# A change to a kernel

A Trainium2 kernel in raw Bass. Each change is traced through the code before it is run; then its result is given, and at the end why.

## The inputs

From the reference program:

~~~python
kernel_name = 'mk_xattn_seq_d1_seqx_r8_9db978'
~~~

The reference program's inputs, by name, type and shape:

~~~text
x: float32 [8, 56, 256]
ctx_2048: float32 [8, 1500, 256]
L0_xattn_ln1_scale: float32 [256]
L0_xattn_ln1_offset: float32 [256]
L0_xattn_wq1: float32 [256, 2048]
L0_xattn_bq1: float32 [2048]
L0_xattn_wk1: float32 [256, 2048]
L0_xattn_bk1: float32 [2048]
L0_xattn_wv1: float32 [256, 2048]
L0_xattn_bv1: float32 [2048]
L0_xattn_wo1: float32 [2048, 256]
L0_xattn_bo1: float32 [256]
L0_xattn_bias_k1: float32 [1, 1, 16, 128]
L0_xattn_bias_v1: float32 [1, 1, 16, 128]
L0_xattn_ln2_scale: float32 [256]
L0_xattn_ln2_offset: float32 [256]
L0_xattn_wq2: float32 [256, 2048]
L0_xattn_bq2: float32 [2048]
L0_xattn_wk2: float32 [256, 2048]
L0_xattn_bk2: float32 [2048]
L0_xattn_wv2: float32 [256, 2048]
L0_xattn_bv2: float32 [2048]
L0_xattn_wo2: float32 [2048, 256]
L0_xattn_bo2: float32 [256]
L0_xattn_bias_k2: float32 [1, 1, 16, 128]
L0_xattn_bias_v2: float32 [1, 1, 16, 128]
L0_xattn_ln_mlp_scale: float32 [256]
L0_xattn_ln_mlp_offset: float32 [256]
L0_xattn_w_fc1: float32 [256, 1024]
L0_xattn_b_fc1: float32 [1024]
L0_xattn_w_fc2: float32 [1024, 256]
L0_xattn_b_fc2: float32 [256]
~~~

## The kernel

This version passes the check below. Parts that the changes do not touch are left out, as marked.

~~~python
import concourse.bass as bass
from concourse import mybir
from contextlib import ExitStack
F32 = mybir.dt.float32
F32R = mybir.dt.float32r
ALU = mybir.AluOpType
ACT = mybir.ActivationFunctionType
X = mybir.AxisListType.X
ds = bass.ds
LAYERS, B, Q, D, H, K, T, F = 2, 8, 56, 256, 16, 128, 1500, 1024
P = 128
DC = D // P
ROWS = B * Q
RG = 4
RGP = ROWS // RG
FLAT = Q * H
TILES = FLAT // P
TQ = P // H
# ... lines 19 to 28 left out
GT = (4, 3)
# ... lines 30 to 32 left out
SUB_LAG, PV_LAG = 14, 17
FIRST_SUMS = {17: (), 18: (), 19: (0, 1), 20: (2, 3)}
AHEAD = 2
FIRST_WIDE = 18
# ... lines 37 to 43 stand in the diff
TURNED = GROUPS - 1
TURN_STEP = 7
NAT_W = 2 * D + 2
FT = F // P
QUADS = H // 4
JOBS = 2 * H
SCALE = float(K) ** -0.5
LN_EPS = 1e-5
HI, LO = 0, 1
TERMS = ((HI, HI), (HI, LO), (LO, HI))
COL_LN = 0
COL_BQ = COL_LN + 3 * 2 * DC
COL_BV = COL_BQ + LAYERS * H
COL_B1 = COL_BV + LAYERS * H
N_COLS = COL_B1 + FT
INIT = 4
LN_CHAIN = 5
EXTRA = 80
LAST_HEAD = (H - 1) * TQ
# ... lines 63 to 65 left out
def build(nc, x_rows, ctx_nat, ctx_tr, weights, cols, out_bias, head_rows, value_rows,
          ident_in, mask_in, pick_in, dk_rows, lb_flat, out):
    stack = ExitStack()
    with stack:
        place_at = [(nc.sbuf_base + 63) // 64 * 64]
        def sb(name, shape, dtype):
            size = 4
            for n in shape[1:]:
                size *= n
            at = place_at[0]
            place_at[0] += (size + 31) // 32 * 32
            return nc.alloc_sbuf_tensor_at(name, shape, dtype, offset=at)
        def sem(name):
            return stack.enter_context(nc.semaphore(name))
# ... lines 80 to 85 left out
        filler = sb("filler", [P, P], F32)
# ... lines 87 to 90 left out
        mx_part = sb("mx_part", [P, BLOCKS, GT[0] * BLOCKS], F32)
        mx_all = sb("mx_all", [P, GT[0] * BLOCKS], F32)
        g_cols = sb("g_cols", [P, DC, H], F32)
        g_parts = sb("g_parts", [P, 2, DC, H], F32R)
        cq = sb("cq", [H, LAYERS], F32)
        dv = sb("dv", [EXTRA, LAYERS, K], F32)
        mask = sb("mask", [EXTRA, H], F32)
        pick = sb("pick", [P, TQ, EXTRA], F32)
# ... lines 99 to 105 stand in the diff
        ln_r = sb("ln_r", [RGP, RG], F32)
        ln_b = sb("ln_b", [RGP, RG], F32)
        p80 = sb("p80", [EXTRA, ROWS], F32R)
        at_turn = place_at[0]
# ... lines 110 to 116 stand in the diff
        slots = [sb("slots0", [XT, NCT, GT[0] * P], F32)]
        at_slots1 = place_at[0]
        slots.append(sb("slots1", [XT, NCT, GT[1] * P], F32))
        at_qs = place_at[0]
        qs = [sb("qs0", [P, 2, DC, GT[0] * P], F32R)]
        at_qs1 = place_at[0]
        qs.append(sb("qs1", [P, 2, DC, GT[1] * P], F32R))
        at_max = place_at[0]
        t_max = [sb(f"t_max{h}", [P, GT[h] * P], F32) for h in range(HALVES)]
        pt = sb("pt", [XT, 2, RING, GT[0] * P], F32R)
# ... lines 127 to 173 left out
        QP_BANK = [[bank[5], bank[6]], [bank[7], bank[2]]]
        C_BANK = [bank[0], bank[1], bank[7], bank[2]]
        Y_BANK = [bank[3], bank[4], bank[6], bank[5]]
        zeroed, filled = sem("zeroed"), sem("filled")
        x_in = [sem(f"x_in{g}") for g in range(RG)]
        tables_in, consts_in, bo_in = sem("tables_in"), sem("consts_in"), sem("bo_in")
        setup_step = sem("setup_step")
        cq_step, cq_ready, dv_ready = sem("cq_step"), sem("cq_ready"), sem("dv_ready")
        nat_in, tr_in = sem("nat_in"), sem("tr_in")
        nat_hi, nat_lo, tr_hi, tr_lo = sem("nat_hi"), sem("nat_lo"), sem("tr_hi"), sem("tr_lo")
        w_in = [sem(f"w_in{u}") for u in range(4)]
        w_hi, w_lo, w_used = sem("w_hi"), sem("w_lo"), sem("w_used")
        hrow_in, vrow_in = sem("hrow_in"), sem("vrow_in")
# ... lines 187 to 193 stand in the diff
        qp_mm, qp_out = sem("qp_mm"), sem("qp_out")
        lb_mm, lb_rows_ready, lb_written = sem("lb_mm"), sem("lb_rows_ready"), sem("lb_written")
        slot_row_in = [sem(f"slot_row_in{h}") for h in range(HALVES)]
        max_row_in = [sem(f"max_row_in{h}") for h in range(HALVES)]
        qs_hi, qs_lo = sem("qs_hi"), sem("qs_lo")
        first_qs_hi, first_qs_lo = sem("first_qs_hi"), sem("first_qs_lo")
        most_qs_hi = sem("most_qs_hi")
        s_mm, copied, max_done = sem("s_mm"), sem("copied"), sem("max_done")
# ... lines 202 to 204 left out
        sub_done, exp_hi, exp_done = sem("sub_done"), sem("exp_hi"), sem("exp_done")
        pt_lo, pv_mm = sem("pt_lo"), sem("pv_mm")
        rden_ready, pn_ready = sem("rden_ready"), sem("pn_ready")
        on_act, on_dve = sem("on_act"), sem("on_dve")
        ot_mm, ot_out, ot_last = sem("ot_mm"), sem("ot_out"), sem("ot_last")
        turned, moved = sem("turned"), sem("moved")
        pn_picked = sem("pn_picked")
        dv80_step, p80_hi, p80_lo = sem("dv80_step"), sem("p80_hi"), sem("p80_lo")
        dvm_ready, oth_early, oth_hi, oth_lo = sem("dvm_ready"), sem("oth_early"), sem("oth_hi"), sem("oth_lo")
        oth_used = sem("oth_used")
        c_mm, c_hi, c_lo, g32_ready = sem("c_mm"), sem("c_hi"), sem("c_lo"), sem("g32_ready")
        y_mm, xb_ready, saved, x_ready = sem("y_mm"), sem("xb_ready"), sem("saved"), sem("x_ready")
        out_written = sem("out_written")
        settled = sem("settled")
        N_TABLES, N_CONSTS = 2, 2
        def settle(eng):
# ... lines 221 to 233 stand in the diff
                eng.sem_inc(counter, INIT)
        qt_tiles = qt[:].rearrange("p n c r -> p c n r")
        def head_rows_of(h):
            return qt[:].rearrange("p n c (h e) -> p c n h e", h=H, e=TQ)[:, :, :, ds(h, 1)].rearrange(
# ... lines 238 to 240 left out
        def by_tile(ap):
            return ap.rearrange("p c (n e) -> p c n e", e=TQ)
# ... lines 243 to 253 left out
        def as_f32(ap):
            return ap.bitcast(F32)
# ... lines 256 to 265 left out
        def scores(h, k, first=False):
# ... lines 267 to 272 left out
        def last_head(ap):
            return ap.rearrange("p c (n r) -> p c n r", r=P)[:, :, :, LAST_HEAD:P]
# ... lines 275 to 284 left out
        def _(sp):
# ... lines 286 to 292 left out
            def load_bias(m):
                sp.wait_ge(xb_ready, INIT + m * RG)
                sp.dma_start(bo[:], out_bias[m:m + 1, :].rearrange("a n -> (a n)").partition_broadcast(RGP)).then_inc(
# ... lines 296 to 304 left out
            def load_nat(batch, n, p):
                sp.wait_ge(nat_lo, INIT + n)
                settle(sp)
                sp.dma_start(nat_stage[:], ctx_nat[ds(batch, 1), ds(p, 1)].rearrange(
                    "a b t c d -> (a b t) c d")).then_inc(nat_in, 16)
            def load_tr(batch, n, p):
                sp.wait_ge(tr_lo, INIT + n)
# ... lines 312 to 321 left out
            sp.wait_ge(zeroed, INIT + 1)
# ... lines 323 to 328 left out
            for l in range(LAYERS):
# ... lines 330 to 334 left out
                for quad in range(QUADS - 1):
                    for u in range(4):
                        load_weight(l * JOBS + quad * 4 + (u + 4), u, l * H + quad * 4 + (u + 1))
                        head = quad * 4 + u
                        if l == 0 and head == 1:
                            load_nat(0, 0, 0)
                        if l == 0 and head - 4 in TR_HEADS[:2]:
                            load_tr(0, TR_HEADS.index(head - 4) + 1, TR_HEADS.index(head - 4) + 1)
                    if quad + 1 < QUADS - 1:
                        load_dk_rest(l, quad + 1)
# ... lines 345 to 351 stand in the diff
                    if not first:
                        sp.wait_ge(mt_turned, INIT + l * GROUPS + b * 2 + (h - 1))
                        settle(sp)
                    sp.dma_start(t_max[h][CT:XT, :], extra_row(b, h)).then_inc(max_row_in[h], 16)
                    if not first:
                        sp.wait_ge(pt_lo, INIT + l * LAYER_STEPS + b * STEPS + (h * NCT - STEPS + 1))
                        settle(sp)
# ... lines 359 to 372 left out
                def batch_loads(b, first, last):
# ... lines 374 to 395 left out
                    if not last:
                        load_nat(batch_at(l, b + 1), nat + PIECES, 0)
                        load_tr(batch_at(l, b + 1), tr + 3, 3)
                sp.wait_ge(lb_rows_ready, INIT + l + 1)
                sp.dma_start(lb_flat[l:l + 1, :].rearrange("a (n h e) -> (a h) n e", h=H, e=TQ),
                             lb_rows[:].rearrange("h (n e) -> h n e", e=TQ)).then_inc(lb_written, 16)
                sp.wait_ge(lb_written, l * 16 + 16)
# ... lines 403 to 408 stand in the diff
                    sp.dma_start(mask[:], mask_in).then_inc(consts_in, 16)
                    sp.dma_start(pick[:], pick_in).then_inc(consts_in, 16)
                batch_loads(0, True, False)
# ... lines 412 to 414 left out
                sp.wait_ge(pt_lo, INIT + l * LAYER_STEPS + (LAYER_STEPS - NCT))
                settle(sp)
# ... lines 417 to 433 left out
        def _(pool):
            def weight_lo(job, u):
                pool.wait_ge(w_hi, INIT + job + 1)
                settle(pool)
                nc.gpsimd.tensor_tensor(w[u][:, LO, :], w_raw[u][:], as_f32(w[u][:, HI, :]),
                                        ALU.subtract).then_inc(w_lo, 1)
            def nat_part_lo(n, p):
# ... lines 441 to 444 left out
                nc.gpsimd.tensor_tensor(lo_part, nat_stage[:], as_f32(hi_part), ALU.subtract).then_inc(nat_lo, 1)
            def tr_part_lo(n, p):
                hi_part, lo_part = piece_views(p)[2:]
                pool.wait_ge(tr_hi, INIT + n + 1)
                settle(pool)
                nc.gpsimd.tensor_tensor(lo_part, tr_stage[:], as_f32(hi_part), ALU.subtract).then_inc(tr_lo, 1)
            def split_q(b, h, half, n):
                src = qt_tiles[:, half, ds(b * TILES + h * GT[0], GT[h])]
                nc.gpsimd.tensor_copy(of_tiles(qs[h][:, HI, half]), src).then_inc(qs_hi, 1)
                pool.wait_ge(qs_hi, INIT + n + 1)
# ... lines 455 to 463 stand in the diff
            nc.gpsimd.memset(nat[96:P, 0, :], 0.0).then_inc(setup_step, 1)
            pool.wait_ge(setup_step, INIT + 2)
            settle(pool)
            nc.gpsimd.memset(nat[:, :, D:D + 2], 1.0).then_inc(setup_step, 1)
            pool.wait_ge(setup_step, INIT + 3)
            settle(pool)
# ... lines 470 to 475 stand in the diff
                weight_lo(u, u)
            pool.wait_ge(h_lo, INIT + DC)
            for u in range(2, 4):
                weight_lo(u, u)
            for l in range(LAYERS):
# ... lines 481 to 492 left out
                def weights_lo(b, i, h, c):
                    pool.wait_ge(exp_done, INIT + l * LAYER_STEPS + b * STEPS + (i + 1))
                    settle(pool)
                    nc.gpsimd.tensor_tensor(split_weights(h, LO, c), logits(h, c),
                                            as_f32(split_weights(h, HI, c)), ALU.subtract).then_inc(pt_lo, 1)
                def batch_steps(b, first, last):
                    pieces = l * KEPT + b * PIECES
                    for k in range(STEPS):
                        i, h, c = lagging(k, SUB_LAG)
                        if i >= 0 or not first:
                            weights_lo(b, i, h, c)
                        if k in SPLIT_SECOND:
                            half = SPLIT_SECOND.index(k)
# ... lines 506 to 514 stand in the diff
                            nat_part_lo(pieces + p, p)
                        if k in TR_STEPS and not last:
                            p = TR_STEPS.index(k)
                            tr_part_lo(pieces + PIECES + p, p)
                        if k + STEPS in TR_STEPS and not first:
                            p = TR_STEPS.index(k + STEPS)
# ... lines 521 to 534 left out
                pool.wait_ge(pt_lo, INIT + (l + 1) * LAYER_STEPS)
# ... lines 536 to 538 left out
                nc.gpsimd.tensor_copy(dv80[:], dv_l).then_inc(dv80_step, 1)
                pool.wait_ge(dv80_step, INIT + l * 2 + 1)
                settle(pool)
                nc.gpsimd.tensor_tensor(dv80[32:64], dv_l[32:64], as_f32(dv80[32:64]),
                                        ALU.subtract).then_inc(dv80_step, 1)
                pool.wait_ge(dv80_step, INIT + l * 2 + 2)
                def mask_values(h, u):
                    nc.gpsimd.tensor_tensor(dvm[u][:], as_f32(dv80[:]), mask[:, ds(h, 1)].to_broadcast([EXTRA, K]),
                                            ALU.mult).then_inc(dvm_ready, 1)
# ... lines 548 to 551 left out
                weight_lo(l * JOBS + (H + 1), 1)
                pool.wait_ge(oth_lo, INIT + l * H + 2)
                for u in range(2, 4):
                    weight_lo(l * JOBS + (H + u), u)
                with pool.Fori(0, QUADS - 1) as quad:
                    for u in range(4):
                        weight_lo(l * JOBS + quad * 4 + (H + 4 + u), u)
                        pool.wait_ge(c_mm, INIT + l * H + quad * 4 + (u + 1))
                        settle(pool)
# ... lines 561 to 566 stand in the diff
                    weight_lo((l + 1) * JOBS + u, u)
            for u in range(4):
                weight_lo(LAYERS * JOBS + 4 + u, u)
        @block.tensor
        def _(pe):
            mm = nc.tensor.matmul
            def keep_busy(n):
                for _ in range(n):
                    mm(IDLE_BANK[:, 0:P], filler[:], filler[:], start=True, stop=True)
            def norm_transposes(m):
                for g in range(RG):
                    pe.wait_ge(xn_act if g % 2 else xn_dve, INIT + m * (RG // 2) + g // 2 + 1)
# ... lines 579 to 584 left out
            def first_blocks(m, job, banks, done):
# ... lines 586 to 588 left out
                pe.wait_ge(w_hi, INIT + job + 2)
                for c in range(DC):
                    pe.wait_ge(h_hi, INIT + m * DC + c + 1)
                    for u in range(2):
                        term(u, HI, HI, c)
                for u in range(2):
                    pe.wait_ge(w_lo, INIT + job + u + 1)
# ... lines 596 to 607 left out
            def project(out_bank, u, job, moving, ready, more):
                pe.wait_ge(w_hi, INIT + job + 1)
                for a, m in TERMS:
                    if (a, m) == (LO, HI):
                        pe.wait_ge(w_lo, INIT + job + 1)
# ... lines 613 to 619 left out
            def queries(u, n, job):
                pe.wait_ge(q_lo, INIT + n - 3)
                project(Q_BANK[u][:, 0:ROWS], u, job, lambda m, c: ht[:, m, c, :], None, False).then_inc(q_mm, 1)
            def carried_queries(u, n):
# ... lines 624 to 627 left out
                pe.wait_ge(qp_out, INIT + 2 * (n - 1))
                pe.wait_ge(q_hi, INIT + n + 1)
                for c in range(DC):
                    for a in (HI, LO):
                        term(a, HI, c)
                pe.wait_ge(q_lo, INIT + n + 1)
                for c in range(DC):
                    term(HI, LO, c).then_inc(qp_mm if c == 0 else w_used, 1)
            def score_chunk(h, c, k, first, first_of=None):
                R = GT[h] * P
                terms = [(half, a, m) for half in range(DC) for a, m in TERMS]
                if first_of is not None:
# ... lines 640 to 646 stand in the diff
            def context_of_high(h, c, j, out_bank):
                hi = split_weights(h, HI, c)[:, j * P:(j + 1) * P]
                mm(out_bank[:, 0:D + 2], hi, ctx_nat_hi(c), start=(c == 0), stop=False, skip_group_check=True)
                mm(out_bank[:, 0:D], hi, ctx_nat_lo(c), start=False, stop=False, skip_group_check=True)
            def context_of_low(h, c, j, out_bank):
                lo = split_weights(h, LO, c)[:, j * P:(j + 1) * P]
# ... lines 653 to 661 left out
            def head_context(u, n, job, extra):
                s = u % 2
                pe.wait_ge(c_lo, INIT + n - 3)
                if extra:
                    project(C_BANK[u][:, 0:ROWS], u, job, lambda m, c: oth[s][:, m, c, :],
                            ((oth_hi, INIT + n + 1), (oth_lo, INIT + n + 1)), True).then_inc(oth_used, 1)
                    pe.wait_ge(dvm_ready, INIT + n + 1)
                    mm(C_BANK[u][:, 0:ROWS], dvm[u][:], p80[:], start=False, stop=True).then_inc(c_mm, 1)
                else:
                    project(C_BANK[u][:, 0:ROWS], u, job, lambda m, c: ht[:, m, c, :], None, False).then_inc(c_mm, 1)
            def first_contexts(n, job):
# ... lines 673 to 677 left out
                for u in range(2):
                    pe.wait_ge(dvm_ready, INIT + n + u + 1)
                    mm(C_BANK[u][:, 0:ROWS], dvm[u][:], p80[:], start=False, stop=True).then_inc(c_mm, 1)
# ... lines 681 to 686 left out
            def output_rows(u, n, first):
# ... lines 688 to 693 left out
                last.then_inc(w_used, 1)
# ... lines 695 to 720 left out
            for l in range(LAYERS):
# ... lines 722 to 737 left out
                pe.wait_ge(saved, INIT + l * RG)
# ... lines 739 to 743 left out
                def group_contexts(b, i, h, c, out_banks, tail_exp):
                    if h == 0 and c % PCT == 0:
                        pe.wait_ge(nat_lo, INIT + l * KEPT + b * PIECES + (i // STEPS) * PIECES + c // PCT + 1)
                    order = (3, 0, 1, 2) if h == 0 else range(GT[h])
                    if tail_exp is not None:
                        pe.wait_ge(exp_hi, INIT + l * SUB_LAG + tail_exp + 1)
                    else:
                        pe.wait_ge(pt_lo, INIT + l * LAYER_STEPS + b * STEPS + (i + 1))
                    for j in order:
                        if c == 0 and j == 3:
                            pe.wait_ge(on_dve, INIT + l * (3 * B) + b * 3 + (i // STEPS) * 3 - 1)
                        elif c == 0 and out_banks is O_LAST and j < 2:
                            pe.wait_ge(copied, INIT + (l + 1) * LAYER_STEPS)
                        elif c == 0 and out_banks is O_LAST:
                            pe.wait_ge(on_act, INIT + (l + 1) * (2 * GROUPS) - 3)
                        elif c == 0 and j in (0, 2):
                            pe.wait_ge(on_act, INIT + l * (2 * GROUPS) + b * 4 + (i // NCT) * 2 + j // 2 - 1)
# ... lines 761 to 765 left out
                    if tail_exp is not None:
                        pe.wait_ge(pt_lo, INIT + l * LAYER_STEPS + b * STEPS + (i + 1))
# ... lines 768 to 770 left out
                def batch_steps(b, first, tail):
                    for k in range(PV_LAG if tail else STEPS):
                        h, c = divmod(k, NCT)
                        before = (b - 1 if h == 0 else b, 1 - h)
# ... lines 775 to 780 stand in the diff
                                pe.wait_ge(qs_lo, INIT + l * (2 * GROUPS - 2) + b * 4 + 2 * h)
                            if h == 0 and c % PCT == 0:
                                pe.wait_ge(tr_lo, INIT + l * KEPT + b * PIECES + c // PCT + 1)
# ... lines 784 to 793 left out
                pe.wait_ge(on_act, INIT + (l + 1) * (2 * GROUPS) - 2)
                pe.wait_ge(on_dve, INIT + (l + 1) * (3 * B) - 1)
                residual(l)
                pe.wait_ge(on_act, INIT + (l + 1) * (2 * GROUPS) - 1)
                pe.wait_ge(on_dve, INIT + (l + 1) * (3 * B))
                context_transposes(0, 2, OT_BANK)
                pe.wait_ge(on_act, INIT + (l + 1) * (2 * GROUPS))
# ... lines 801 to 817 left out
            pe.wait_ge(c_lo, INIT + LAYERS * H - 2)
            first_blocks(LAYERS, LAYERS * JOBS, C_BANK, c_mm)
            output_quad(LAYERS * H, LAYERS * JOBS, False, True, False)
            output_quad(LAYERS * H + 4, LAYERS * JOBS + 4, False, False, True)
        @block.scalar
        def _(act):
            go = nc.scalar.activation
            def weight_hi(job, u, n_raw):
# ... lines 826 to 834 stand in the diff
                    go(xn[:, g, :], Y_BANK[g][0:RGP, 0:D] if m else xres[:, g, :], ACT.Identity,
                       bias=ln_b[:, g:g + 1], scale=ln_r[:, g:g + 1]).then_inc(xn_act, 1)
            def norm(m):
                at = m * (2 * DC) + COL_LN
                act.wait_ge(xt_mm, INIT + m * DC + DC)
                go(ht[:, HI, 0, :], LN_BANK[0][:, 0:ROWS], ACT.Identity, bias=col[:, ds(at + DC, 1)],
                   scale=col[:, ds(at, 1)]).then_inc(h_hi, 1)
                act.wait_ge(h32_ready, INIT + m * DC + 1)
                go(ht[:, HI, 1, :], ht32[:, 1, :], ACT.Copy).then_inc(h_hi, 1)
            for g in range(2, RG):
                act.dma_start(xres[:, g], x_rows[:, g]).then_inc(x_in[g], 16)
# ... lines 846 to 861 stand in the diff
                first_at = batch_at(l, 0) * TILES
                def query_hi(u, h):
# ... lines 864 to 869 stand in the diff
                        if not (last_quad and u == 3):
                            query_hi((u + 1) % 4, quad * 4 + (u + 1))
                        if u == 0:
                            weight_hi(l * JOBS + quad * 4 + 3, 3, l * 8 + quad)
                        elif not last_quad:
                            weight_hi(l * JOBS + quad * 4 + (u + 3), u - 1, l * 8 + quad + 1)
                        if last_quad and u == 3:
                            act.wait_ge(qp_out, INIT + l * (2 * H) + 2 * (H - 1))
                            act.wait_ge(gp_used, INIT + (l + 1) * H)
                            for half in range(DC):
# ... lines 880 to 898 stand in the diff
                    rounded = go(split_weights(h, HI, c), logits(h, c), ACT.Exp)
                    if tail:
                        rounded.then_inc(exp_hi, 1)
                    go(logits(h, c), logits(h, c), ACT.Exp).then_inc(exp_done, 1)
                def normalized(b, h, out_banks):
                    act.wait_ge(rden_ready, INIT + l * GROUPS + b * 2 + (h + 1))
                    act.wait_ge(turned, INIT + l * TURNED + b * 2 + h)
                    for j in range(0, GT[h], 2):
                        go(on[:, j], out_banks[j][:, 0:D + 2], ACT.Copy,
                           scale=rden[:, ds(batch_at(l, b) * TILES + (h * GT[0] + j), 1)]).then_inc(on_act, 1)
                def copy_first(n):
# ... lines 910 to 916 left out
                    go(slot(h, c), scores(h, n, True), ACT.Copy).then_inc(copied, 1)
                def batch_steps(b, first, tail):
                    for k in range(PV_LAG if tail else STEPS):
# ... lines 920 to 933 left out
                        if not first and not tail:
# ... lines 935 to 938 left out
                            go(slot(h, c), scores(h, k), ACT.Copy).then_inc(copied, 1)
# ... lines 940 to 947 left out
                for s in range(2):
                    go(by_tile(oth[s][:, HI])[:, :, early], head_rows_of(s)[:, :, early],
                       ACT.Copy).then_inc(oth_early, 1)
# ... lines 951 to 955 left out
                go(qt_tiles[:, :, last_at - GT[1]:last_at - 1],
                   OT_BANK[:, 0:DC * 2 * P].rearrange("p (c n r) -> p c n r", c=DC, r=P), ACT.Copy).then_inc(ot_out, 1)
                act.wait_ge(ot_out, INIT + l + 1)
                act.wait_ge(ot_last, INIT + l + 1)
                act.wait_ge(moved, INIT + (l + 1) * (TURNED * MOVES * 16))
                for s in range(2):
                    go(by_tile(oth[s][:, HI])[:, :, late], head_rows_of(s)[:, :, late],
                       ACT.Copy).then_inc(oth_hi, 1)
                act.wait_ge(pn_picked, INIT + l + 1)
                go(p80[:].rearrange("p (t e) -> p t e", e=TQ), PICK_BANK[0:EXTRA, 0:ROWS].rearrange(
                    "p (e t) -> p t e", e=TQ), ACT.Copy).then_inc(p80_hi, 1)
                def context_hi(h, s, free):
                    act.wait_ge(oth_used, INIT + free)
                    go(by_tile(oth[s][:, HI]), head_rows_of(h), ACT.Copy).then_inc(oth_hi, 1)
                def head_context(u, h):
                    act.wait_ge(c_mm, INIT + l * H + h + 1)
                    go(cs[u][:, HI, :], C_BANK[u][:, 0:ROWS], ACT.Identity,
                       bias=col[:, ds(l * H + h + COL_BV, 1)]).then_inc(c_hi, 1)
# ... lines 974 to 976 left out
                def output_quad(quad, first_quad, last_quad):
                    for u in range(4):
                        if first_quad and u == 0:
                            weight_hi(l * JOBS + (H + 4), 0, l * 8 + 5)
                        if not (last_quad and u >= 2):
# ... lines 982 to 999 stand in the diff
                    go(xres[:, g, :], Y_BANK[g][0:RGP, 0:D], ACT.Copy).then_inc(saved, 1)
            def gelu(f):
                n = LAYERS * H + f
                act.wait_ge(c_mm, INIT + n + 1)
                act.wait_ge(c_lo, INIT + n - 1)
                go(g32[f % 2][:], C_BANK[f % 4][:, 0:ROWS], ACT.Gelu,
                   bias=col[:, COL_B1 + f:COL_B1 + f + 1]).then_inc(g32_ready, 1)
                act.wait_ge(g32_ready, INIT + f + 1)
                go(cs[f % 4][:, HI, :], g32[f % 2][:], ACT.Copy).then_inc(c_hi, 1)
# ... lines 1009 to 1013 left out
        def _(dve):
            V = nc.vector
            def rows_of(m, g):
                return Y_BANK[g][0:RGP, 0:D] if m else xres[:, g, :]
            def statistics(m, g):
                V.bn_stats(ln_stat[:, g, :], rows_of(m, g)).then_inc(ln_stats, 1)
            def aggregate(m, g):
                dve.wait_ge(ln_stats, INIT + m * RG + g + 1)
                V.bn_aggr(ln_mv[:, g, :], ln_stat[:, g, :]).then_inc(ln_aggr, 1)
            def norm(m, while_waiting):
# ... lines 1024 to 1031 stand in the diff
                dve.wait_ge(ln_chain, INIT + base + 3)
                V.scalar_tensor_tensor(ln_r[:], ln_u[:], 1.5, ln_y[:], ALU.add, ALU.mult).then_inc(ln_chain, 1)
                dve.wait_ge(ln_chain, INIT + base + 4)
                V.scalar_tensor_tensor(ln_b[:], ln_mv[:, :, 0], -1.0, ln_r[:], ALU.mult, ALU.mult).then_inc(ln_chain, 1)
# ... lines 1036 to 1042 stand in the diff
                    dve.wait_ge(xt_mm, INIT + m * DC + DC)
                    if c == 0:
                        dve.wait_ge(h_hi, INIT + m * DC + 1)
                    at = m * (2 * DC) + (COL_LN + c)
                    V.tensor_scalar(ht32[:, c, :], LN_BANK[c][:, 0:ROWS], col[:, ds(at, 1)], col[:, ds(at + DC, 1)],
                                    ALU.mult, ALU.add).then_inc(h32_ready, 1)
                dve.wait_ge(h32_ready, INIT + m * DC + DC)
                for c in range(DC):
                    dve.wait_ge(h_hi, INIT + m * DC + c + 1)
                    V.tensor_tensor(ht[:, LO, c, :], ht32[:, c, :], as_f32(ht[:, HI, c, :]),
                                    ALU.subtract).then_inc(h_lo, 1)
            def add_bias(m):
                dve.wait_ge(bo_in, m * 16 + 16)
                dve.wait_ge(saved, INIT + m * RG)
# ... lines 1057 to 1066 left out
            def rows_complete(n, jobs, g):
                if g < RG - 1:
                    dve.wait_ge(y_mm, INIT + n * (RG - 1) + g + 1)
                else:
                    dve.wait_ge(w_used, INIT + jobs)
# ... lines 1072 to 1078 left out
            def output_sum():
                dve.wait_ge(xb_ready, INIT + LAYERS * RG + RG)
                for g in range(RG):
                    rows_complete(LAYERS, LAYERS * JOBS + FT, g)
                    V.tensor_tensor(xres[:, g, :], Y_BANK[g][0:RGP, 0:D], xres[:, g, :], ALU.add).then_inc(x_ready, 1)
            def key_bias_product(m, h, u, n_raw, first):
# ... lines 1085 to 1087 left out
                V.tensor_tensor(g_prod[s][:], w_raw[u][:, 0:DC * K].rearrange("p (c k) -> p c k", c=DC),
                                dk.rearrange("p (a k) -> p a k", a=1).to_broadcast([P, DC, K]),
                                ALU.mult).then_inc(gp_ready, 1)
                dve.wait_ge(gp_ready, INIT + m * H + h + 1)
                V.tensor_reduce(g_cols[:, :, ds(h, 1)], g_prod[s][:], X, ALU.add).then_inc(gp_used, 1)
            def bias_differences():
                dve.wait_ge(hrow_in, 16)
                V.tensor_tensor(hdiff[:], hrow[:, 0], hrow[:, 1], ALU.subtract).then_inc(dk_ready, 1)
                dve.wait_ge(dk_ready, INIT + 1)
                V.tensor_tensor(hprod[:], hdiff[:], hrow[:, 2], ALU.mult).then_inc(cq_step, 1)
                dve.wait_ge(cq_step, INIT + 1)
                V.tensor_reduce(cq[:], hprod[:], X, ALU.add).then_inc(cq_ready, 1)
            def value_difference():
                dve.wait_ge(vrow_in, 3 * 16)
                V.tensor_tensor(dv[:], vrow[:, 0], vrow[:, 1], ALU.subtract).then_inc(dv_ready, 1)
            V.memset(filler[:], 0.0).then_inc(filled, 1)
# ... lines 1104 to 1108 left out
            norm(0, bias_differences)
            value_difference()
            for l in range(LAYERS):
                first_at = batch_at(l, 0) * TILES
                def query_lo(u, h):
                    dve.wait_ge(q_hi, INIT + l * H + h + 1)
                    V.scalar_tensor_tensor(qh[u][:, LO, :], Q_BANK[u][:, 0:ROWS], col[:, ds(l * H + h + COL_BQ, 1)],
                                           as_f32(qh[u][:, HI, :]), ALU.add, ALU.subtract).then_inc(q_lo, 1)
# ... lines 1117 to 1129 stand in the diff
                            key_bias_product(l, quad * 4 + (u + 2), (u + 2) % 4, l * 8 + quad + (u + 2) // 4, False)
                        if l == 0 and h in TR_HEADS:
                            tr_part_hi(TR_HEADS.index(h), TR_HEADS.index(h))
                        if l == 0 and h in NAT_HEADS:
                            nat_part_hi(NAT_HEADS.index(h), NAT_HEADS.index(h))
# ... lines 1135 to 1142 left out
                else:
                    query_lo(0, 0)
                    query_lo(1, 1)
                    query_quad(0, True, False)
                    with dve.Fori(1, QUADS - 1) as quad:
                        query_quad(quad, False, False)
                    query_quad(QUADS - 1, False, True)
                for half in range(DC):
# ... lines 1151 to 1159 stand in the diff
                dve.wait_ge(rows_set, INIT + (l + 1) * HALVES)
                dve.wait_ge(cq_ready, INIT + 1)
                V.tensor_scalar(lb_rows[:], LB_BANK[0:H, 0:ROWS], cq[:, ds(l, 1)], SCALE,
                                ALU.add, ALU.mult).then_inc(lb_rows_ready, 1)
                def shifted(b, i, h, c):
                    if c == 0:
                        dve.wait_ge(copied, INIT + l * LAYER_STEPS + b * STEPS + (i + NCT))
                        dve.wait_ge(slot_row_in[h], (l * B + b) * 16 + (i // STEPS + 1) * 16)
                        dve.wait_ge(shift_ready, INIT + l * GROUPS + b * 2 + (i // NCT + 1))
                    V.tensor_tensor(logits(h, c), logits(h, c), shift(h, c), ALU.subtract).then_inc(sub_done, 1)
                def chunk_max(b, k, h, c, first):
                    done = (l * GROUPS + b * 2 + h) * (NCT - 1)
                    from_copy = first and k != NCT - 1
                    if from_copy:
                        dve.wait_ge(copied, INIT + l * LAYER_STEPS + (k + 1))
                    else:
                        dve.wait_ge(s_mm, INIT + l * LAYER_STEPS + b * STEPS + (k + 1))
                    if c == 1:
                        dve.wait_ge(copied, INIT + l * LAYER_STEPS + b * STEPS + k)
# ... lines 1179 to 1213 left out
                def normalized(b, h, out_banks):
# ... lines 1215 to 1222 left out
                    for j in range(1, n, 2):
                        V.tensor_scalar(on[:, j], out_banks[j][:, 0:D + 2], rden[:, ds(batch_at(l, b) * TILES + (h * GT[0] + j), 1)],
                                        None, ALU.mult).then_inc(on_dve, 1)
                def extra_weights(b, h):
                    dve.wait_ge(on_act, INIT + l * (2 * GROUPS) + b * 4 + (2 * h + 2))
                    dve.wait_ge(on_dve, INIT + l * (3 * B) + b * 3 + (2 + h))
                    V.tensor_copy(pn_extra[:, tiles_of(batch_at(l, b), h)], on[:, 0:GT[h], D + 1]).then_inc(pn_ready, 1)
                def turn_context(b, h):
                    extra_weights(b, h)
                    dve.wait_ge(moved, INIT + (l * TURNED + b * 2 + h) * (MOVES * 16))
                    V.transpose(turn[:, 0:GT[h]], on[:, 0:GT[h], 0:D]).then_inc(turned, 1)
                def batch_steps(b, first, last, tail):
                    pieces = l * KEPT + b * PIECES
                    scored = INIT + l * LAYER_STEPS + b * STEPS
                    for k in range(PV_LAG if tail else STEPS):
# ... lines 1238 to 1252 left out
                        if c == 0 and ended:
                            turned_max(*ended)
                            gathered_max(*ended)
# ... lines 1256 to 1262 stand in the diff
                            dve.wait_ge(pv_mm, scored - STEPS + NCT + PCT * (p + 1))
                            nat_part_hi(pieces + p, p)
                        if k in TR_STEPS and not last:
                            p = TR_STEPS.index(k)
                            tr_part_hi(pieces + PIECES + p, p)
                        if k + STEPS in TR_STEPS and not first and not tail:
                            p = TR_STEPS.index(k + STEPS)
# ... lines 1270 to 1290 left out
                for s in range(2):
                    dve.wait_ge(oth_hi, INIT + l * H + s + 1)
                    V.tensor_tensor(by_tile(oth[s][:, LO])[:, :, late], head_rows_of(s)[:, :, late],
                                    by_tile(as_f32(oth[s][:, HI]))[:, :, late], ALU.subtract).then_inc(oth_lo, 1)
                def context_lo(h, s):
                    dve.wait_ge(oth_hi, INIT + l * H + h + 1)
                    V.tensor_tensor(by_tile(oth[s][:, LO]), head_rows_of(h), by_tile(as_f32(oth[s][:, HI])),
                                    ALU.subtract).then_inc(oth_lo, 1)
                def head_context(u, h):
                    dve.wait_ge(c_hi, INIT + l * H + h + 1)
                    V.scalar_tensor_tensor(cs[u][:, LO, :], C_BANK[u][:, 0:ROWS], col[:, ds(l * H + h + COL_BV, 1)],
                                           as_f32(cs[u][:, HI, :]), ALU.add, ALU.subtract).then_inc(c_lo, 1)
                dve.wait_ge(p80_hi, INIT + l + 1)
                p80_l = p80[64:EXTRA].rearrange("p (t e) -> p t e", e=TQ)
                V.tensor_tensor(p80_l, PICK_BANK[64:EXTRA, 0:ROWS].rearrange("p (e t) -> p t e", e=TQ),
                                as_f32(p80_l), ALU.subtract).then_inc(p80_lo, 1)
# ... lines 1307 to 1384 left out
~~~

## The check

Each version is built for the chip and then run in the instruction-level simulator with its race detector on. The run must end, and the outputs must be finite and agree with the reference within bounds. A version can fail by a data race, a semaphore race, a deadlock, NaN or inf, wrong values, a read of memory that it has not written, or a refusal by the build. The simulator fills memory that was never written with NaN and refuses most reads of bytes that still belong to an earlier tile. The race detector takes semaphore waits and drains, with what follows from them, as order. Queue order serves between TensorE's matmuls and transposes, except in the row-tile case below; on another engine it does not order a compute instruction's write after an earlier compute instruction's read, whatever the distance. It also counts as data races, when nothing orders them, two engines on one PSUM bank and 32-partition quadrant, reads included; two matmuls from different row tiles of one tiling mode into one bank and quadrant; and two Pool instructions in which different Q7 cores both read or both write the same 16 partitions, the cores being counted from each operand's start partition. A wait on an engine's compute instruction covers its earlier compute instructions. Most reads of SBUF or PSUM bytes last written under another tensor's name are refused, padding included.

## Change 1, to the kernel above

~~~diff
--- before.py
+++ after.py
@@ -37,7 +37,7 @@
 RING = 4
 NAT_STEPS = (9, 13, 17, 21)
 TR_STEPS = (18, 22, 26, 30)
-TR_HEADS, NAT_HEADS, FIRST_NAT = (2, 5, 9, 12), (7, 13), {2: 3, 3: 9}
+TR_HEADS, NAT_HEADS, FIRST_NAT = (2, 5, 9, 12), (7,), {1: 1, 2: 7, 3: 16}
 SPLIT_NEXT, SPLIT_SECOND = (12, 15), (0, 4)
 QUARTER, QUARTERS = 32, 4
 MOVES = QUARTERS * QUARTERS
@@ -99,7 +99,7 @@
         ln_stat = sb("ln_stat", [RGP, RG, 6], F32)
         ln_mv = sb("ln_mv", [RGP, RG, 2], F32)
         ln_v = sb("ln_v", [RGP, RG], F32)
-        eps = sb("eps", [RGP, 1], F32)
+        minus_half = sb("minus_half", [RGP, RG], F32)
         ln_y = sb("ln_y", [RGP, RG], F32)
         ln_t = sb("ln_t", [RGP, RG], F32)
         ln_u = sb("ln_u", [RGP, RG], F32)
@@ -110,7 +110,7 @@
         dk_first = sb("dk_first", [P, 4 * K], F32)
         g_prod = [sb(f"g_prod{s}", [P, DC, K], F32) for s in range(2)]
         assert place_at[0] - at_turn == GT[0] * D * 4
-        act_ready = sb("act_ready", [RGP, 1], F32)
+        act_ready = sb("act_ready", [P, 1], F32)
         N_TR, N_NAT = DC * 2 * T, NCT * NAT_W
         ctx = sb("ctx", [P, N_TR + N_NAT], F32R)
         at_slots0 = place_at[0]
@@ -187,7 +187,7 @@
         dk_ready, dk_written = sem("dk_ready"), sem("dk_written")
         dk_first_in, dk_rest_in = sem("dk_first_in"), sem("dk_rest_in")
         gp_ready, gp_used, g_split = sem("gp_ready"), sem("gp_used"), sem("g_split")
-        ln_stats, ln_aggr, ln_chain, ln_root = sem("ln_stats"), sem("ln_aggr"), sem("ln_chain"), sem("ln_root")
+        ln_stats, ln_aggr, ln_chain, ln_pow = sem("ln_stats"), sem("ln_aggr"), sem("ln_chain"), sem("ln_pow")
         xn_dve, xn_act, xt_mm = sem("xn_dve"), sem("xn_act"), sem("xt_mm")
         h32_ready, h_hi, h_lo = sem("h32_ready"), sem("h_hi"), sem("h_lo")
         q_mm, q_hi, q_lo = sem("q_mm"), sem("q_hi"), sem("q_lo")
@@ -221,13 +221,13 @@
             eng.sem_inc(settled, 1)
         started_by = {
             "pe": [w_used, xt_mm, q_mm, qp_mm, lb_mm, s_mm, pv_mm, ot_mm, pn_picked, oth_used, c_mm, y_mm],
-            "act": [saved, ln_root, xn_act, w_hi, h_hi, q_hi, qp_out, most_qs_hi, first_qs_hi, copied, exp_hi, exp_done, on_act, ot_out,
+            "act": [saved, xn_act, w_hi, h_hi, q_hi, qp_out, most_qs_hi, first_qs_hi, copied, exp_hi, exp_done, on_act, ot_out,
                     p80_hi, oth_early, oth_hi, c_hi, g32_ready],
             "dve": [filled, x_ready, ln_stats, ln_aggr, ln_chain, xn_dve, h32_ready, h_lo, dk_ready, cq_step, cq_ready,
                     dv_ready, gp_ready, gp_used, g_split, q_lo, first_qs_lo, lb_rows_ready, nat_hi, tr_hi, max_done,
                     mt_turned, mt_reduced, mt_gathered, max_spread, shift_ready, rows_set, sub_done, rden_ready, pn_ready, on_dve, ot_last, turned, moved, p80_lo,
                     oth_lo, c_lo, xb_ready],
-            "pool": [zeroed, setup_step, nat_lo, tr_lo, w_lo, qs_hi, qs_lo, pt_lo, dv80_step, dvm_ready],
+            "pool": [zeroed, setup_step, nat_lo, tr_lo, w_lo, ln_pow, qs_hi, qs_lo, pt_lo, dv80_step, dvm_ready],
         }
         def start(eng, name):
             for counter in started_by[name]:
@@ -345,7 +345,6 @@
                 if l == 0:
                     load_nat(0, 1, 1)
                     load_tr(0, PIECES - 1, PIECES - 1)
-                    load_nat(0, 2, 2)
                 def extra_row(b, h):
                     return lb_flat[l:l + 1, ds(batch_at(l, b) * FLAT + h * GT[0] * P, GT[h] * P)]
                 def load_extra(b, h, first):
@@ -403,6 +402,7 @@
                 for h in range(HALVES):
                     load_extra(0, h, True)
                 if l == 0:
+                    load_nat(0, 2, 2)
                     load_nat(0, 3, 3)
                 load_bias(l)
                 if l == 0:
@@ -455,9 +455,13 @@
                 settle(pool)
                 nc.gpsimd.tensor_tensor(of_tiles(qs[h][:, LO, half]), src, of_tiles(as_f32(qs[h][:, HI, half])),
                                         ALU.subtract).then_inc(qs_lo, 1)
+            def norm(m):
+                pool.wait_ge(ln_chain, INIT + m * LN_CHAIN + 1)
+                settle(pool)
+                nc.gpsimd.tensor_tensor(ln_y[:], ln_v[:], minus_half[:], ALU.pow).then_inc(ln_pow, 1)
             start(pool, "pool")
             nc.gpsimd.memset(vrow[:], 0.0).then_inc(zeroed, 1)
-            nc.gpsimd.memset(eps[:], LN_EPS).then_inc(setup_step, 1)
+            nc.gpsimd.memset(minus_half[:], -0.5).then_inc(setup_step, 1)
             nat = as_f32(ctx[:, N_TR:N_TR + N_NAT]).rearrange("p (t d) -> p t d", t=NCT)
             pool.wait_ge(setup_step, INIT + 1)
             settle(pool)
@@ -470,6 +474,7 @@
             nc.gpsimd.memset(nat[0:CT, :, D + 1], 0.0).then_inc(setup_step, 1)
             pool.wait_ge(setup_step, INIT + 4)
             settle(pool)
+            norm(0)
             pool.wait_ge(xn_dve, INIT + RG // 2)
             pool.wait_ge(xn_act, INIT + RG // 2)
             for u in range(2):
@@ -506,9 +511,12 @@
                             if half == 0:
                                 pool.wait_ge(s_mm, INIT + l * LAYER_STEPS + b * STEPS + 1)
                                 settle(pool)
+                                if first:
+                                    pool.wait_ge(qp_out, INIT + (l + 1) * (2 * H))
+                                    settle(pool)
                             split_q(batch_at(l, b), 1, half, l * (2 * GROUPS - 2) + b * 4 + half)
                         if l == 0 and first and k in FIRST_NAT.values():
-                            p = 2 + list(FIRST_NAT.values()).index(k)
+                            p = 1 + list(FIRST_NAT.values()).index(k)
                             nat_part_lo(p, p)
                         if k in NAT_STEPS and not first:
                             p = NAT_STEPS.index(k)
@@ -561,6 +569,7 @@
                         mask_values(quad * 4 + (u + 4), u)
                 for u in range(2):
                     weight_lo((l + 1) * JOBS + u, u)
+                norm(l + 1)
                 pool.wait_ge(xn_dve, INIT + (l + 2) * (RG // 2))
                 pool.wait_ge(xn_act, INIT + (l + 2) * (RG // 2))
                 for u in range(2, 4):
@@ -640,7 +649,7 @@
                     terms = [(half, a, m) for m in (HI, LO) for half in range(DC) for a in (HI, LO)[:2 - m]]
                 for half, a, m in terms:
                     if first_of is not None and (half, a) == (0, HI):
-                        pe.wait_ge(first_qs_lo if m else first_qs_hi, INIT + first_of + 1)
+                        pe.wait_ge(first_qs_lo if m else first_qs_hi, INIT + (first_of + 1) * DC)
                     last = mm(scores(h, k, first), ctx_tr_chunk(half, a, c), qs[h][:, m, half, 0:R],
                               start=(half, a, m) == terms[0], stop=(half, a, m) == terms[-1])
                 last.then_inc(s_mm, 1)
@@ -775,6 +784,8 @@
                         group = l * GROUPS + b * 2 + h
                         if not tail:
                             banks = len(FIRST_BANKS) if first and k < FIRST_WIDE else len(S_BANK)
+                            if first and k == 2:
+                                pe.wait_ge(qp_out, INIT + (l + 1) * (2 * H))
                             if not (first and k < banks):
                                 pe.wait_ge(copied, INIT + l * LAYER_STEPS + b * STEPS + (k + 1 - banks))
                             if c == 0 and not (first and h == 0):
@@ -826,9 +837,6 @@
                 act.wait_ge(w_in[u], n_raw * 16 + 16)
                 act.wait_ge(w_used, INIT + job - 3)
                 go(w[u][:, HI, :], w_raw[u][:], ACT.Copy).then_inc(w_hi, 1)
-            def root(m):
-                act.wait_ge(ln_aggr, INIT + m * RG + RG)
-                go(ln_y[:], ln_mv[:, :, 1], ACT.Abs_reciprocal_sqrt, bias=eps[:]).then_inc(ln_root, 1)
             def norm_rows(m):
                 act.wait_ge(ln_chain, INIT + m * LN_CHAIN + LN_CHAIN)
                 for g in range(1, RG, 2):
@@ -846,16 +854,13 @@
             for u in range(2):
                 act.dma_start(w_raw[u][:], weights[u]).then_inc(w_in[u], 16)
             start(act, "act")
-            act.wait_ge(setup_step, INIT + 1)
-            settle(act)
-            go(act_ready[:], eps[:], ACT.Abs_reciprocal_sqrt)
-            root(0)
+            act.wait_ge(filled, INIT + 1)
+            go(act_ready[:], filler[:, 0:1], ACT.Copy)
             for u in range(3):
                 act.wait_ge(w_in[u], 16)
                 go(w[u][:, HI, :], w_raw[u][:], ACT.Copy).then_inc(w_hi, 1)
-                if u == 0:
+                if u == 1:
                     norm_rows(0)
-                if u == 1:
                     act.wait_ge(tables_in, 16 * N_TABLES)
                     norm(0)
             for l in range(LAYERS):
@@ -864,6 +869,8 @@
                     act.wait_ge(q_mm, INIT + l * H + h + 1)
                     go(qh[u][:, HI, :], Q_BANK[u][:, 0:ROWS], ACT.Identity,
                        bias=col[:, ds(l * H + h + COL_BQ, 1)]).then_inc(q_hi, 1)
+                def last_query(u, c):
+                    return QP_BANK[u % 2][c][:, 0:ROWS].rearrange("p (n e) -> p n e", e=TQ)[:, first_at:first_at + GT[0]]
                 def query_quad(quad, last_quad):
                     for u in range(4):
                         h = quad * 4 + u
@@ -880,19 +887,21 @@
                                 go(most_heads(qs[0][:, HI, half]), qt_tiles[:, half, first_at:first_at + GT[0], 0:LAST_HEAD],
                                    ACT.Copy).then_inc(most_qs_hi, 1)
                         act.wait_ge(qp_mm, INIT + l * H + h + 1)
+                        if last_quad and u == 3:
+                            for c in range(DC):
+                                if c == 1:
+                                    act.wait_ge(w_used, INIT + l * JOBS + h + 1)
+                                go(last_head(qs[0][:, HI])[:, c], last_query(u, c), ACT.Copy, scale=SCALE).then_inc(first_qs_hi, 1)
+                            act.wait_ge(first_qs_lo, INIT + (l + 1) * DC)
                         for c in range(DC):
                             if c == 1:
                                 act.wait_ge(w_used, INIT + l * JOBS + h + 1)
                             go(head_rows_of(h)[:, c], QP_BANK[u % 2][c][:, 0:ROWS].rearrange("p (n e) -> p n e", e=TQ),
                                ACT.Copy, scale=SCALE).then_inc(qp_out, 1)
-                        if last_quad and u == 1:
-                            go(act_ready[:], eps[:], ACT.Exp)
                 query_hi(0, 0)
                 with act.Fori(0, QUADS - 1) as quad:
                     query_quad(quad, False)
                 query_quad(QUADS - 1, True)
-                act.wait_ge(qp_out, INIT + (l + 1) * (2 * H))
-                go(last_head(qs[0][:, HI]), qt_tiles[:, :, first_at:first_at + GT[0], LAST_HEAD:P], ACT.Copy).then_inc(first_qs_hi, 1)
                 def weights_hi(b, i, h, c, tail=False):
                     act.wait_ge(sub_done, INIT + l * LAYER_STEPS + b * STEPS + (i + 1))
                     act.wait_ge(pv_mm, INIT + l * LAYER_STEPS + b * STEPS + (i + 1 - RING))
@@ -982,18 +991,13 @@
                             head_context((u + 2) % 4, quad * 4 + (u + 2))
                         if not last_quad:
                             context_hi(quad * 4 + (u + 4), u % 2, l * H + quad * 4 + (u + 3))
-                        if not (first_quad and u == 0) and not (last_quad and u == 3):
+                        if not (first_quad and u == 0) and not (last_quad and u == 3 and l + 1 < LAYERS):
                             weight_hi(l * JOBS + quad * 4 + (H + 4 + u), u, l * 8 + quad + 5)
-                        if last_quad and u == 1:
-                            go(act_ready[:], eps[:], ACT.Abs_reciprocal_sqrt)
                 output_quad(0, True, False)
                 with act.Fori(1, QUADS - 1) as quad:
                     output_quad(quad, False, False)
                 output_quad(QUADS - 1, False, True)
-                root(l + 1)
                 norm_rows(l + 1)
-                if l + 1 == LAYERS:
-                    weight_hi(LAYERS * JOBS + 3, 3, LAYERS * 8)
                 norm(l + 1)
                 act.wait_ge(xn_dve, INIT + (l + 2) * (RG // 2))
                 for g in range(RG):
@@ -1024,8 +1028,8 @@
                 base = m * LN_CHAIN
                 dve.wait_ge(ln_aggr, INIT + m * RG + RG)
                 V.tensor_scalar(ln_v[:], ln_mv[:, :, 1], LN_EPS, None, ALU.add).then_inc(ln_chain, 1)
-                dve.wait_ge(ln_chain, INIT + base + 1)
-                dve.wait_ge(ln_root, INIT + m + 1)
+                while_waiting()
+                dve.wait_ge(ln_pow, INIT + m + 1)
                 V.scalar_tensor_tensor(ln_t[:], ln_v[:], -0.5, ln_y[:], ALU.mult, ALU.mult).then_inc(ln_chain, 1)
                 dve.wait_ge(ln_chain, INIT + base + 2)
                 V.tensor_tensor(ln_u[:], ln_t[:], ln_y[:], ALU.mult).then_inc(ln_chain, 1)
@@ -1036,7 +1040,6 @@
                 for g in range(0, RG, 2):
                     V.tensor_scalar(xn[:, g, :], rows_of(m, g), ln_mv[:, g, 0:1], ln_r[:, g:g + 1],
                                     ALU.subtract, ALU.mult).then_inc(xn_dve, 1)
-                while_waiting()
                 if m == 0:
                     dve.wait_ge(tables_in, 16 * N_TABLES)
                 for c in (1, 0):
@@ -1117,13 +1120,13 @@
                 def query_quad(quad, first_quad, last_quad):
                     for u in range(4):
                         h = quad * 4 + u
+                        if not (last_quad and u == 3) and not (first_quad and u == 0):
+                            query_lo((u + 1) % 4, quad * 4 + (u + 1))
                         if last_quad and u == 2:
                             dve.wait_ge(gp_used, INIT + (l + 1) * H)
                             V.tensor_copy(g_parts[:, HI], g_cols[:]).then_inc(g_split, 1)
                             dve.wait_ge(g_split, INIT + 2 * l + 1)
                             V.tensor_tensor(g_parts[:, LO], g_cols[:], as_f32(g_parts[:, HI]), ALU.subtract).then_inc(g_split, 1)
-                        if not (last_quad and u == 3) and not (first_quad and u == 0):
-                            query_lo((u + 1) % 4, quad * 4 + (u + 1))
                         if u == 2 and not last_quad:
                             dve.wait_ge(dk_rest_in, quad * 16 + (l * (QUADS - 1) + 1) * 16)
                         if not (first_quad and u < 2) and not (last_quad and u >= 2):
@@ -1151,9 +1154,11 @@
                     dve.wait_ge(most_qs_hi, INIT + l * DC + half + 1)
                     V.tensor_tensor(most_heads(qs[0][:, LO, half]), qt_tiles[:, half, first_at:first_at + GT[0], 0:LAST_HEAD],
                                     most_heads(as_f32(qs[0][:, HI, half])), ALU.subtract)
-                dve.wait_ge(first_qs_hi, INIT + l + 1)
-                V.tensor_tensor(last_head(qs[0][:, LO]), qt_tiles[:, :, first_at:first_at + GT[0], LAST_HEAD:P],
-                                last_head(as_f32(qs[0][:, HI])), ALU.subtract).then_inc(first_qs_lo, 1)
+                for c in range(DC):
+                    dve.wait_ge(first_qs_hi, INIT + l * DC + c + 1)
+                    V.scalar_tensor_tensor(last_head(qs[0][:, LO])[:, c], QP_BANK[1][c][:, 0:ROWS].rearrange(
+                        "p (n e) -> p n e", e=TQ)[:, first_at:first_at + GT[0]], SCALE, last_head(as_f32(qs[0][:, HI]))[:, c],
+                        ALU.mult, ALU.subtract).then_inc(first_qs_lo, 1)
                 dve.wait_ge(lb_mm, INIT + l + 1)
                 for h in range(HALVES):
                     V.memset(t_max[h][P - BLOCK:P], LOWEST).then_inc(rows_set, 1)
@@ -1256,7 +1261,7 @@
                         if c == 1 and ended and not first:
                             spread_max(*ended)
                         if l == 0 and first and k in FIRST_NAT.values():
-                            p = 2 + list(FIRST_NAT.values()).index(k)
+                            p = 1 + list(FIRST_NAT.values()).index(k)
                             nat_part_hi(p, p)
                         if k in NAT_STEPS and not first and not tail:
                             p = NAT_STEPS.index(k)
~~~

### Trace

1. The diff in order:
   - `NAT_HEADS` shrinks to (7,), and `FIRST_NAT` becomes {1:1, 2:7, 3:16}.
   - `eps` [112,1] becomes `minus_half` [112,4]. `act_ready` becomes [P,1].
   - Semaphore `ln_root` becomes `ln_pow`, moved from the act start list to the pool list.
   - SP issues `load_nat(0,2,2)` after the `load_extra` calls.
   - Pool gains `norm(m)`, a pow into `ln_y`, at two places. It also gains a `qp_out` wait before the first split of `qs[1]`, and new piece indices.
   - PE scores wait for `first_qs_*` at (l+1)*DC, and for `qp_out` at k==2.
   - ACT loses `root` and the `Abs_reciprocal_sqrt` and `Exp` table warmers. `norm_rows(0)` moves to u==1. The last query head is written straight from PSUM into `qs[0]`. The weight_hi condition changes.
   - DVE calls `while_waiting()` earlier and waits for `ln_pow`. `query_lo` moves ahead of the g split. The low last-head parts come from `QP_BANK[1]`.

2. Space. `sb` pads to 32 bytes per partition: eps took 32, minus_half takes 16 padded to 32, and act_ready takes 4 padded to 32 before and after. No address moves, and the assertion on `at_turn` is unaffected.

3. LayerNorm chain. DVE writes `ln_v` and increments ln_chain to base+1. Pool waits for INIT+5m+1, computes `ln_y = ln_v ** minus_half`, and increments `ln_pow`. DVE waits for INIT+m+1.
   - DVE dropped its own wait for base+1. Is its read of ln_v ordered? Pool's wait stands between them, so the ln_pow wait implies it.
   - Overwriting `ln_y` for m+1: DVE's earlier reads precede the ln_chain count that Pool awaits. Overwriting `ln_v` follows Pool's read through the previous ln_pow wait.
   - The counts are 5 per norm, matching LN_CHAIN. The value v^-0.5 is then refined by (1.5-0.5vy²)y, which is right.
   - Both inputs and the output are SBUF at partition 0, legal for Pool by memory. The Trainium skill does not say whether pow has any restriction there.

4. Writers of minus_half. Its memset increments setup_step to INIT+1. Pool waits up to INIT+4 and settles before `norm(0)`. The removed ACT wait on setup_step protected only eps. ACT now reads `filler[:, 0:1]` after `filled` reaches INIT+1, which DVE's filler memset raises. Shapes are [P,1] on both sides.

5. Does moving `while_waiting()` hang? For m=0 it is `bias_differences`, which waits for hrow_in (a load) and for its own dk_ready and cq_step. The later arguments are in lines left out. Could one be `add_bias(l+1)`, which waits for saved at (l+1)*RG? ACT raises that only after its `norm(l+1)`, which waits for h32_ready. In the old position that too came after while_waiting, so the passing kernel would already have hung. That argument is excluded.

6. Pool `norm(l+1)` sits after weight_lo of jobs 32(l+1)+0 and +1. Their w_hi comes from ACT's last quad at u=0 and 1, needing w_used of job-3 (29 and 30 of 32 for l=0). No LayerNorm output is involved, so there is no cycle. The later xn waits follow the pow.

7. weight_hi in the last quad. For l=0, u=3 is skipped, as before. For l=1, job = 32+12+20+3 = 67 and n_raw = 8+3+5 = 16, the same values as the removed call `LAYERS * JOBS + 3, 3, LAYERS * 8`. It waits for w_used 64, the last output job. Head 15's c_hi was issued at u=1, so PE can reach 64. Raw slot 3 was freed by Pool's weight_lo of job 63 in its Fori.

8. Start of ACT: w_hi 0 and 1, then norm_rows(0), norm(0), then w_hi 2. PE transposes need xn from norm_rows; Pool's weight_lo waits for xn anyway. No piece of norm needs w_hi 2.

9. Last query head. `QP_BANK[3 % 2]` is banks 7 and 2. ACT waits for qp_mm 16, reads bank 7 to HI c=0, waits for w_used, and reads bank 2 to HI c=1. DVE reads bank 7 after first_qs_hi 1 and bank 2 after 2.
   - Do ACT and DVE meet in a bank? During DVE c=0, ACT may read bank 2 only. After that ACT holds at `first_qs_lo` (l+1)*DC before rereading bank 7. Different banks are allowed; collisions go by bank and quadrant, as the Trainium skill's PSUM page states.
   - Is there a cycle? DVE needs most_qs_hi and first_qs_hi, both issued by ACT before that wait. PE needs neither for qp_mm or w_used.
   - Shapes: 448 columns are 56 tiles of 8; four tiles give [P,4,8], matching `last_head(...)[:, c]`. SCALE is applied in both; LO = x*SCALE - HI.
   - Counts: two per layer, with PE waiting for (l+1)*2 and DVE for 2l+c+1.

10. What did the old first_qs_hi imply? It followed all of qp_out. Now scores k=0 and 1 can run while ACT and DVE read banks 7 and 2. PE's wait for qp_out at k==2 guards the later banks. FIRST_BANKS[0:2] stand in a left-out line, so their disjointness cannot be confirmed. Head 14's banks 5 and 6 were drained before first_qs_hi.
   - Pool's split of the second half reads qt, last head included. The new wait `qp_out, INIT + (l + 1) * (2 * H)` comes before half 0, and half 1 follows it on Pool.
   - ACT's slot writes follow its own qp_out, and later qt readers come after k=2.

11. DVE order at last quad, u=2: query_lo(3,15) now precedes the g split. It needs q_hi 16, from q_mm 16. Would PE wait for g_split before that matmul? The PE loop is in left-out lines 722-737; no printed line shows such an order. The g split itself still awaits gp_used 16, supplied at u=0 and 1.

12. Context pieces. Piece 0 is converted at head 7. `load_nat(0,1,1)` waits for nat_lo 1, available then. DVE and Pool convert piece 1 at k=1, 2 at k=7, 3 at k=16. SP loads piece 2 after nat_lo 2 and piece 3 after nat_lo 3.
   - Could SP block something DVE needs before k=1? The extra rows and lb_flat are sent first; the earlier order could not have worked with piece 1 at k=1, so the move matters. After the move nothing printed up to k=7 awaits SP, the context pieces themselves apart; slot_row_in is needed at k=14 and its loads are ahead.
   - Consumption: PE needs nat_lo 1 at k=17, 2 at k=20, 3 at k=23 and 4 at k=26. Piece 3 at k=16 is in time. Index 1+0,1,2 gives 1,2,3.
   - Pool's head-phase conversions are left out.

13. Weighing: the new counts and orders whose lines are printed check out. The riskiest new access is DVE's read of banks 7 and 2 beside ACT and PE. ACT's side is closed by `act.wait_ge(first_qs_lo, INIT + (l + 1) * DC)`, and PE's by the k==2 qp_out wait, provided the first two score banks are others. The g split order is the second residual doubt. The forecast is a pass.

Verdict before the run: it passes the check (chance of passing: 75 in 100).

### Result

The version passed the check. It also gave the right result on a Trainium2 chip.

## Why change 1 passed

A near version failed with a data race:

~~~text
RaceCondition: Single-core race (core 0)
READ(qt_49) without proper synchronization with prior op WRITE(qt_49) which is Activation instruction #76, but this READ is only synchronized with Activation instructions through #75.
Prior Instruction I-6552 : ACT Activation wait:S[first_qs_lo]>=6 out=[dt.float32@qt_49_set+120:[[14336, 128], [256, 56], [1, 8]]] in=[dt.float32@psum_set+3584:[[4096, 128], [1, 448]], 0, 0.08838834764831845, 0] func=ActivationFunctionType.Copy  update:S[qp_out]++1
Current Instruction I-1503 :  PL TensorCopy out=[dt.float32r@qs1_85_set:[[1536, 128], [1, 384]]] in=[dt.float32@qt_49_set+1024:[[14336, 128], [256, 3], [1, 128]]]  update:S[qs_hi]++1
~~~

From that version to this one:

~~~diff
--- before.py
+++ after.py
@@ -512,4 +512,7 @@
                                 pool.wait_ge(s_mm, INIT + l * LAYER_STEPS + b * STEPS + 1)
                                 settle(pool)
+                                if first:
+                                    pool.wait_ge(qp_out, INIT + (l + 1) * (2 * H))
+                                    settle(pool)
                             split_q(batch_at(l, b), 1, half, l * (2 * GROUPS - 2) + b * 4 + half)
                         if l == 0 and first and k in FIRST_NAT.values():
~~~

The change lets the last head's part of `qs[0]` come straight from PSUM. ACT now raises `first_qs_hi`, waits for `first_qs_lo`, and only then copies head 15 into `qt`. Before, `first_qs_hi` followed a wait for all of `qp_out`, so a score matmul's `s_mm` implied a finished `qt`. Now `s_mm` at INIT+1 covers only what the first score chunk needs.

Pool's `split_q` reads `qt` for `qs[1]`. Its protection is the added `pool.wait_ge(qp_out, INIT + (l + 1) * (2 * H))`, 36 for layer 0. Half 1 follows on the same engine.

The near version lacks exactly that wait. Its message names ACT's copy from `psum_set+3584`, which is bank 7, into `qt_49_set+120`, which is `LAST_HEAD`. That copy waited for `first_qs_lo` at 6 = INIT + DC. The reader is Pool's TensorCopy from offset 1024, tile 4, whose 128 columns include 120 to 127. It was ordered only through ACT #75, likely the second `first_qs_hi` copy. The rule comes from the message and the stated check: a read on another engine needs a wait that covers the write.

PSUM reads stay apart because ACT holds at `first_qs_lo` before rereading bank 7, and PE waits for `qp_out` at k == 2.

The trace in hindsight. The forecast was right. Step 10 decided it: it saw that `first_qs_hi` no longer implies all of `qp_out`, and closed Pool's read of `qt` with the new wait. Step 13 ranked the PSUM reads as riskier, but the near version broke at `qt`.

Step 12 is false in "the earlier order could not have worked with piece 1 at k=1". The old `load_nat(0, 2, 2)` waits for nat_lo INIT+2, which piece 1 at k=1 supplies, and no printed line up to there awaits the SP loads queued behind it (not run). Its "PE needs nat_lo 1 at k=17" also passes over `FIRST_SUMS`, which lists nothing for 17 and 18 and (0, 1) for 19, so the first batch seems to need piece 0 only at k=19; the lines that use the table are left out, and a later need does not harm the conclusion.

Steps 5, 10, 11 and 12 leaned on left-out lines. The pass settles the doubts about the first score banks, the g split order and the pow on Pool.

To carry over. When a copy is moved ahead of the write whose completion its semaphore used to imply, list every reader on other engines that relied on that implied order, and check that each now has a wait that covers the write.
